# A change to a kernel

A Trainium2 kernel in raw Bass. Each change is traced through the code before it is run; then its result is given, and at the end why.

## The inputs

The reference program's inputs, by name, type and shape:

~~~text
r_bottom_output: float32 [2048, 128]
ids: int32 [2048, 26]
tbl_0: float32 [1250, 128]
tbl_1: float32 [12500, 128]
tbl_2: float32 [1250, 128]
tbl_3: float32 [12500, 128]
tbl_4: float32 [125000, 128]
tbl_5: float32 [1250, 128]
tbl_6: float32 [1000, 128]
tbl_7: float32 [1250, 128]
tbl_8: float32 [12500, 128]
tbl_9: float32 [1250, 128]
tbl_10: float32 [12500, 128]
tbl_11: float32 [12500, 128]
tbl_12: float32 [1250, 128]
tbl_13: float32 [12500, 128]
tbl_14: float32 [1000, 128]
tbl_15: float32 [12500, 128]
tbl_16: float32 [12500, 128]
tbl_17: float32 [1000, 128]
tbl_18: float32 [1250, 128]
tbl_19: float32 [1250, 128]
tbl_20: float32 [1000, 128]
tbl_21: float32 [1000, 128]
tbl_22: float32 [1250, 128]
tbl_23: float32 [1250, 128]
tbl_24: float32 [1250, 128]
tbl_25: float32 [1250, 128]
W_top1: float32 [479, 512]
b_top1: float32 [512]
W_top2: float32 [512, 256]
b_top2: float32 [256]
W_top3: float32 [256, 1]
~~~

## The kernel

This version passes the check below.

~~~python
import concourse.bass as bass
import numpy as np
from concourse import mybir
from contextlib import ExitStack
P = 128
BATCH = 2048
TILES = BATCH // P
D = 128
TABLES = 26
SLOTS = TABLES + 1
PAD = 32
NG = SLOTS - 1
HALF = SLOTS // 2
PAIRS = SLOTS * (SLOTS - 1) // 2
N1, N2 = 512, 256
C1 = N1 // P
PARTS = 2
GATHERED = 16
EXTRA = 2
HOT = TABLES - GATHERED
HOT_BASE = HOT - EXTRA
FOUR = 4
BLOCKS = P // PAD
TILE_COLUMNS = BLOCKS * GATHERED // FOUR
BOTTOM_SLOT = GATHERED + EXTRA
ROWS = 128
RING = 5
TURNED = 2
SHARING = 2
KEPT = 17
STAGES = 5
ONEHOTS = 6
BOTTOMS = 6
PIECE_MAX = 4
BITE = 2
RUNS = 2
THIRDS = [0, 21, 43, 64]
SPLIT_STEPS = 3
GROUPS_PER_BANK = 16
CHUNKS = [min(P, PAIRS - P * c) for c in range(-(-PAIRS // P))]
TAKEN = [8, 9, 9, 10, 9, 10, 9]
GROUPS = len(TAKEN)
STARTS = [sum(TAKEN[:n]) for n in range(GROUPS + 1)]
GROUP_OF = [n for n in range(GROUPS) for _ in range(TAKEN[n])]
WIDE = PAD * max(TAKEN)
UNITS = BLOCKS * TILES
LAST = UNITS - 2 * BLOCKS
THIRD = 2
HOTS = [HOT_BASE] + [HOT] * (GROUPS - 1)
FIRST = [sum(HOTS[:n]) for n in range(GROUPS + 1)]
ORDER = [list(range(HOTS[n])) if n < 2 else list(range(HOT))[::-1] for n in range(GROUPS)]
LOOKUPS = [(n, u) for n in range(GROUPS) for u in ORDER[n]]
LEAD = 4
SIDE = UNITS
STREAM = [0, 1, SIDE] + list(range(2, UNITS))
HEAD_TURNS = {1: 0, 2: 1, 4: SIDE, 6: 2, 7: 3}
TURN_FROM, TURN_TO = 10, UNITS - BLOCKS
BY_DMA = list(range(TURN_FROM, TURN_TO))
DIRECT = [n for n in STREAM if n not in BY_DMA]
NTH = {n: k for order in (DIRECT, BY_DMA) for k, n in enumerate(order)}
MOVED = {n: k + 1 for k, n in enumerate(STREAM)}
JOBS = [(2 * m, 2 * m + 1) for m in range(TILES // 2 - 1)] + [(TILES - 2,), (TILES - 1,)]
JOB_OF = {t: (g, tiles.index(t)) for g, tiles in enumerate(JOBS) for t in tiles}
def fold_rows(k):
    ends = [0] + [-(-(HALF + P * (c + 1)) // NG) for c in range(len(CHUNKS) - 1)] + [HALF + 1]
    return ends[k], ends[k + 1]
def hot_slot(u):
    return BOTTOM_SLOT + 1 + u if u < HOT_BASE else GATHERED + u - HOT_BASE
def pieces(chunks, most):
    return list(range(0, chunks, most)) + [chunks]
def kept(begin, end):
    out = []
    while begin < end:
        stop = min(end, (begin // KEPT + 1) * KEPT)
        out.append((begin, stop, slice(begin % KEPT, begin % KEPT + stop - begin)))
        begin = stop
    return out
def pick(rows):
    order = sorted(range(TABLES), key=lambda f: (rows[f], f))
    return order[:HOT], sorted(order[HOT:])
def features(hot, gathered):
    return [1 + f for f in gathered + hot[HOT_BASE:]] + [0] + [1 + f for f in hot[:HOT_BASE]]
def pair_row(a, b):
    f, g = min(a, b), max(a, b)
    return f * SLOTS - f * (f + 1) // 2 + g - f - 1
def folded_pairs():
    out = []
    for e in range(HALF, HALF + PAIRS):
        r, c = e // NG, e % NG
        if c >= HALF - r:
            out.append((HALF - r, c + 1))
        else:
            out.append((HALF + r, HALF + 1 + r + c))
    return out
def build(nc, table, rows_in, side_in, hot_ids, hot_tables, bottom_t, w1, b1, w2, row_vecs, out):
    fp32, fp32r, i16, i32 = mybir.dt.float32, mybir.dt.float32r, mybir.dt.int16, mybir.dt.int32
    ALU = mybir.AluOpType
    ACT = mybir.ActivationFunctionType
    HC = [t.shape[1] // D for t in hot_tables]
    HC_MAX = max(HC)
    PIECE = [pieces(c, PIECE_MAX) for c in HC]
    BITES = [pieces(c, BITE) for c in HC]
    FIRST_PIECE = [sum(len(p) - 1 for p in PIECE[:u]) for u in range(HOT + 1)]
    PIECE_OF = [(u, h) for u in range(HOT) for h in range(len(PIECE[u]) - 1)]
    ASKED = [(i, u, h) for i, (n, u) in enumerate(LOOKUPS) for h in range(len(BITES[u]) - 1)]
    FIRST_ASKED = [sum(1 for i, u, h in ASKED if LOOKUPS[i][0] < n) for n in range(GROUPS)]
    ASKED_AT = {(i, h): p for p, (i, u, h) in enumerate(ASKED)}
    LATE_PIECES = list(range(FIRST_PIECE[HOT_BASE], FIRST_PIECE[HOT]))
    PER_STEP = -(-len(LATE_PIECES) // SPLIT_STEPS)
    PRODUCTS = [[PARTS * sum(HC[u] for u in order[:k]) for k in range(len(order) + 1)] for order in ORDER]
    with ExitStack() as ctx:
        def sb(name, shape, dt=fp32):
            return ctx.enter_context(nc.sbuf_tensor(name, shape, dt))
        def ps(name, shape, dt=fp32):
            return ctx.enter_context(nc.psum_tensor(name, shape, dt))
        def sem(name):
            return ctx.enter_context(nc.semaphore(name))
        ident = sb("ident", [P, P])
        rows_sb = sb("rows_sb", [P, (TILES + 1) * TILE_COLUMNS], i32)
        side_sb = sb("side_sb", [P, 2 * FOUR], i32)
        idx = rows_sb[:, TILE_COLUMNS:(TILES + 1) * TILE_COLUMNS]
        X = sb("X", [P, RING, BLOCKS, D])
        planes = sb("planes", [P, TURNED, BLOCKS, 2, D], i16)
        turned = sb("turned", [P, TURNED, 2 * BLOCKS, P], i16)
        XT = sb("XT", [P, KEPT, PAD, SLOTS])
        ids_wide = sb("ids_wide", [ROWS, HOT, WIDE], i16)
        row_number = sb("row_number", [P, HC_MAX], i16)
        row_value = sb("row_value", [P, HC_MAX])
        minus_number = sb("minus_number", [P, HC_MAX], i16)
        minus_value = sb("minus_value", [P, HC_MAX])
        stage_sb = sb("stage_sb", [ROWS, STAGES * PIECE_MAX * D])
        stage = [stage_sb[:, PIECE_MAX * D * s:PIECE_MAX * D * (s + 1)] for s in range(STAGES)]
        tab = [sb(f"tab{u}", [ROWS, PARTS, HC[u] * D], fp32r) for u in range(HOT)]
        onehot = [sb(f"onehot{s}", [ROWS, BITE, WIDE], fp32r) for s in range(ONEHOTS)]
        bottomT = sb("bottomT", [P, BOTTOMS, P])
        Z = sb("Z", [P, NG, PAD])
        side = Z[:].rearrange("p g f -> p (g f)")[:, 0:FOUR * D].rearrange("p (k d) -> p k d", k=FOUR)
        folded = sb("folded", [P, HALF + 1, NG])
        fill_mask = sb("fill_mask", [P, HALF - 1, HALF - 1])
        w1_sb = sb("w1_sb", [P, len(CHUNKS) + 1, N1])
        w2_sb = sb("w2_sb", [P, C1, N2])
        b1_sb = sb("b1_sb", [P, C1])
        vec_sb = sb("vec_sb", [P, 2, N2])
        h1T = stage_sb[:, 0:C1 * 2 * P].rearrange("p (c s) -> p c s", c=C1)
        zt_at = [C1 * 2 * P + len(CHUNKS) * 2 * P * s for s in range(3)]
        ZT = [stage_sb[:, zt_at[s]:zt_at[s + 1]].rearrange("p (c t s) -> p c t s", t=2, s=P) for s in range(2)]
        h2 = sb("h2", [P, N2])
        y = sb("y", [P, TILES])
        distance = turned[:].rearrange("p s k r -> p (s k r)").bitcast(fp32)[:, 0:WIDE]
        xt_ps = ps("xt_ps", [P, 512])
        gram_ps = ps("gram_ps", [P, 2, 512])
        hot_ps = [ps(f"hot_ps{b}", [P, 512]) for b in range(2)]
        zt_ps = ps("zt_ps", [P, 512])
        h2_ps = ps("h2_ps", [P, 512])
        h1_ps = ps("h1_ps", [P, 512])
        rows_head_in = sem("rows_head_in")
        rows_loaded = sem("rows_loaded")
        side_loaded = sem("side_loaded")
        idx_head_ready = sem("idx_head_ready")
        idx_ready = sem("idx_ready")
        side_ready = sem("side_ready")
        side_gathered = sem("side_gathered")
        gathered = [sem(f"gathered{g}") for g in range(RING)]
        ids_first_in = sem("ids_first_in")
        ids_low_in = sem("ids_low_in")
        ids_high_in = sem("ids_high_in")
        stage_in = [sem(f"stage_in{s}") for s in range(STAGES)]
        bottom_in = [sem(f"bottom_in{s}") for s in range(BOTTOMS // 2)]
        w1_in = sem("w1_in")
        w2_in = sem("w2_in")
        b1_in = sem("b1_in")
        vecs_in = sem("vecs_in")
        ident_zero = sem("ident_zero")
        ident_ready = sem("ident_ready")
        mask_ones = sem("mask_ones")
        mask_ready = sem("mask_ready")
        rows_counted = sem("rows_counted")
        row_values = sem("row_values")
        minus_counted = sem("minus_counted")
        minus_values = sem("minus_values")
        distance_ready = sem("distance_ready")
        onehot_shared = sem("onehot_shared")
        pads_zero = sem("pads_zero")
        zt_pads_zero = sem("zt_pads_zero")
        part0 = sem("part0")
        part1 = sem("part1")
        onehot_ready = sem("onehot_ready")
        piece_used = sem("piece_used")
        hot_full = sem("hot_full")
        hot_placed = sem("hot_placed")
        bottom_placed = sem("bottom_placed")
        planes_ready = sem("planes_ready")
        xt_full = sem("xt_full")
        turned_in = [sem(f"turned_in{s}") for s in range(TURNED)]
        xt_moved = sem("xt_moved")
        gram_full = sem("gram_full")
        z_ready = sem("z_ready")
        last_copied = sem("last_copied")
        last_folded = sem("last_folded")
        last_turned = sem("last_turned")
        last_moved = sem("last_moved")
        folded_high = sem("folded_high")
        folded_all = sem("folded_all")
        zt_full = sem("zt_full")
        zt_moved = sem("zt_moved")
        h1_full = sem("h1_full")
        h1_moved = sem("h1_moved")
        h2_full = sem("h2_full")
        h2_moved = sem("h2_moved")
        prod_done = sem("prod_done")
        y_out = sem("y_out")
        block = ctx.enter_context(nc.Block())
        def wait(eng, s, value):
            if value > 0:
                eng.wait_ge(s, value)
        def hot_bank(i):
            if i < FIRST[THIRD]:
                return hot_ps[i % 2]
            return (hot_ps[0], hot_ps[1], xt_ps)[(i - FIRST[THIRD]) % 3]
        def width(n):
            return PAD * TAKEN[n]
        def last_bank(c):
            return (zt_ps, gram_ps[:, 0, :], gram_ps[:, 1, :])[c]
        def h2_half(t):
            return h2_ps[:, N2 * (t % 2):N2 * (t % 2 + 1)]
        def h1_bank(g, c):
            if g < len(JOBS) - 1:
                return h1_ps[:, 2 * P * (c % 2):2 * P * (c % 2) + P * len(JOBS[g])]
            return (h1_ps, hot_ps[0], hot_ps[1], xt_ps)[c][:, 0:P]
        def slice_of(b, begin=0, end=RUNS):
            n = GROUP_OF[b] + 1
            if n == GROUPS:
                return n, 0, 0
            at = RUNS * (b - STARTS[n - 1])
            slices = RUNS * TAKEN[n - 1]
            return n, PRODUCTS[n][-1] * (at + begin) // slices, PRODUCTS[n][-1] * (at + end) // slices
        def ended(b):
            n, low, high = slice_of(b)
            return [FIRST[n] + k for k in range(HOTS[n % GROUPS]) if low < PRODUCTS[n % GROUPS][k + 1] <= high]
        def placed_in(b):
            early = STARTS[GROUP_OF[b] + 2] - KEPT if GROUP_OF[b] + 2 <= GROUPS else 0
            if b < early:
                return []
            if b == early:
                return [i for k in range(STARTS[GROUP_OF[b]], b + 1) for i in ended(k)]
            return ended(b)
        def pieces_ended(b):
            n, low, high = slice_of(b)
            return [ASKED_AT[FIRST[n] + k, h] for k, u in enumerate(ORDER[n % GROUPS]) for h in range(len(BITES[u]) - 1)
                    if low < PRODUCTS[n % GROUPS][k] + PARTS * BITES[u][h + 1] <= high]
        def is_shared(p):
            i, u, h = ASKED[p]
            return LOOKUPS[i][0] < SHARING and h == 1 and i > 0
        def shared_until(p):
            return sum(1 for k in range(p) if is_shared(k))
        def is_last(p):
            i, u, h = ASKED[p]
            return h == len(BITES[u]) - 2
        def asked_of(q):
            u, k = PIECE_OF[q]
            return [ASKED_AT[u, h] for h in range(len(BITES[u]) - 1) if PIECE[u][k] <= BITES[u][h] < PIECE[u][k + 1]]
        def wait_bottom(eng, t):
            eng.wait_ge(bottom_in[t // 2 % 3], 16 * (t // BOTTOMS + 1))
        @block.sync
        def _(sp):
            LOW = HOT // 2
            def turn(n):
                k = NTH[n]
                if k == 0:
                    sp.wait_ge(onehot_shared, shared_until(len(ASKED)))
                sp.wait_ge(planes_ready, k + 1)
                if k >= TURNED:
                    sp.wait_ge(xt_moved, MOVED[BY_DMA[k - TURNED]])
                sp.dma_start_transpose(turned[:, k % TURNED, :, :], planes[:, k % TURNED, :, :, :].rearrange("p k h d -> p (k h d)")
                                       ).then_inc(turned_in[k % TURNED], 16)
            def load_low_ids(n):
                sp.wait_ge(onehot_ready, ASKED_AT[FIRST[n - 1] + LOW, 0])
                if n <= SHARING:
                    sp.wait_ge(onehot_shared, shared_until(ASKED_AT[FIRST[n - 1] + LOW, 0]))
                sp.dma_start(ids_wide[:, 0:LOW, 0:width(n)],
                             hot_ids[n:n + 1, 0:LOW, 0:width(n)].to_broadcast([ROWS, LOW, width(n)])
                             ).then_inc(ids_low_in, 16)
            def load_high_ids(n):
                wait(sp, onehot_ready, ASKED_AT[FIRST[n], 0])
                if 0 < n <= SHARING:
                    sp.wait_ge(onehot_shared, shared_until(ASKED_AT[FIRST[n], 0]))
                sp.dma_start(ids_wide[:, LOW:HOTS[n], 0:width(n)],
                             hot_ids[n:n + 1, LOW:HOTS[n], 0:width(n)].to_broadcast([ROWS, HOTS[n] - LOW, width(n)])
                             ).then_inc(ids_high_in, 16)
            def load_piece(q):
                u, h = PIECE_OF[q]
                begin, end = PIECE[u][h], PIECE[u][h + 1]
                wait(sp, part1, q - STAGES + 1)
                sp.dma_start(stage[q % STAGES][:, 0:D * (end - begin)], hot_tables[u][:, D * begin:D * end]
                             ).then_inc(stage_in[q % STAGES], 16)
            def load_bottom(k):
                slot = k % (BOTTOMS // 2)
                if k >= BOTTOMS // 2:
                    sp.wait_ge(h1_full, C1 * (k - BOTTOMS // 2 + 1))
                    sp.wait_ge(bottom_placed, 2 * (k - BOTTOMS // 2 + 1))
                sp.dma_start(bottomT[:, 2 * slot:2 * slot + 2, :], bottom_t[:, 2 * k:2 * k + 2, :]
                             ).then_inc(bottom_in[slot], 16)
            sp.dma_start(rows_sb[:, 0:2 * TILE_COLUMNS], rows_in[:, 0:2 * TILE_COLUMNS]).then_inc(rows_head_in, 16)
            sp.dma_start(side_sb[:], side_in).then_inc(side_loaded, 16)
            for q in range(STAGES):
                load_piece(q)
            sp.dma_start(rows_sb[:, 2 * TILE_COLUMNS:], rows_in[:, 2 * TILE_COLUMNS:]).then_inc(rows_loaded, 16)
            load_high_ids(0)
            for q in range(STAGES, FIRST_PIECE[HOT_BASE]):
                load_piece(q)
            sp.dma_start(b1_sb[:], b1).then_inc(b1_in, 16)
            load_bottom(0)
            load_low_ids(1)
            for q in LATE_PIECES[0:PER_STEP]:
                load_piece(q)
            load_high_ids(1)
            for q in LATE_PIECES[PER_STEP:]:
                load_piece(q)
            load_bottom(1)
            load_bottom(2)
            sp.dma_start(w1_sb[:], w1).then_inc(w1_in, 16)
            sp.dma_start(w2_sb[:], w2).then_inc(w2_in, 16)
            sp.dma_start(vec_sb[:], row_vecs.to_broadcast([P, 2, N2])).then_inc(vecs_in, 16)
            for b in range(LAST):
                n = GROUP_OF[b]
                if b == STARTS[n + 1] - 3 and n + 2 < GROUPS:
                    load_low_ids(n + 2)
                if b == STARTS[n] and 0 < n < GROUPS - 1:
                    load_high_ids(n + 1)
                if b + LEAD in BY_DMA:
                    turn(b + LEAD)
                k = b // (2 * BLOCKS) + 1
                if b % (2 * BLOCKS) == 3 and BOTTOMS // 2 <= k < TILES // 2:
                    load_bottom(k)
            sp.wait_ge(prod_done, TILES)
            sp.dma_start(out, y[:]).then_inc(y_out, 16)
            sp.wait_ge(y_out, 16)
        @block.gpsimd
        def _(pool):
            pool.memset(ident[:], 0.0).then_inc(ident_zero, 1)
            pool.wait_ge(ident_zero, 1)
            pool.affine_select(out=ident[:], in_=ident[:], compare_op=ALU.not_equal, fill=1.0, base=0,
                               pattern=[[-1, P]], channel_multiplier=1).then_inc(ident_ready, 1)
            pool.iota(row_number[:], pattern=[[ROWS, HC_MAX]], base=0, channel_multiplier=1
                      ).then_inc(rows_counted, 1)
            pool.iota(minus_number[:], pattern=[[-ROWS, HC_MAX]], base=0, channel_multiplier=-1
                      ).then_inc(minus_counted, 1)
            pool.memset(fill_mask[:], 1.0).then_inc(mask_ones, 1)
            pool.wait_ge(mask_ones, 1)
            pool.affine_select(out=fill_mask[:], in_=fill_mask[:], compare_op=ALU.is_ge, fill=0.0,
                               base=HALF - 2, pattern=[[-1, HALF - 1], [-1, HALF - 1]], channel_multiplier=0
                               ).then_inc(mask_ready, 1)
            pool.wait_ge(idx_head_ready, 1)
            for n in STREAM:
                if n == BLOCKS:
                    pool.wait_ge(idx_ready, 1)
                if n == SIDE:
                    pool.wait_ge(side_ready, 1)
                    for k in range(FOUR):
                        pool.indirect_dma_start(side[:, k, :], None, table,
                                                bass.IndirectOffsetOnAxis(side_sb[:, k:k + 1], 0)
                                                ).then_inc(side_gathered, 16)
                    continue
                before = n - RING
                if before >= 0 and before in BY_DMA:
                    pool.wait_ge(planes_ready, NTH[before] + 1)
                elif before >= 0:
                    pool.wait_ge(xt_full, NTH[before] + 1)
                for k in range(FOUR):
                    column = FOUR * n + k
                    pool.indirect_dma_start(X[:, n % RING, k, :], None, table,
                                            bass.IndirectOffsetOnAxis(idx[:, column:column + 1], 0)
                                            ).then_inc(gathered[n % RING], 16)
        @block.tensor
        def _(pe):
            def transposes(n):
                if n not in DIRECT:
                    return
                if n == SIDE:
                    pe.wait_ge(side_gathered, 16 * FOUR)
                else:
                    pe.wait_ge(gathered[n % RING], 16 * FOUR * (n // RING + 1))
                if NTH[n] > 0:
                    pe.wait_ge(xt_moved, MOVED[DIRECT[NTH[n] - 1]])
                for k in range(FOUR):
                    rows = side[:, k, :] if n == SIDE else X[:, n % RING, k, :]
                    mm = pe.transpose(xt_ps[:, P * k:P * (k + 1)], rows, ident[:])
                mm.then_inc(xt_full, 1)
            def gram_wait(b):
                t, j = b // BLOCKS, b % BLOCKS
                n = GROUP_OF[b]
                if b == 0:
                    pe.wait_ge(pads_zero, 1)
                pe.wait_ge(xt_moved, max(MOVED[b], MOVED[SIDE]))
                if b == STARTS[n]:
                    pe.wait_ge(hot_placed, FIRST[n + 1])
                if j == 0:
                    pe.wait_ge(bottom_placed, t + 1)
                    wait(pe, z_ready, t)
            def strips(b, begin, end):
                if begin == 0:
                    gram_wait(b)
                if begin < PAD < end:
                    gram_wait(b + 1)
                for k in range(begin, end):
                    at_block, pos = b + k // PAD, PAD * (b % BLOCKS) + k
                    group, q = pos // 4, pos % 4
                    at = NG * (group % GROUPS_PER_BANK)
                    sample = XT[:, at_block % KEPT, k % PAD, :]
                    mm = pe.matmul(gram_ps[PAD * q:PAD * q + SLOTS, group // GROUPS_PER_BANK, at:at + NG],
                                   sample, sample[:, 1:SLOTS], start=True, stop=True)
                if begin < PAD <= end or end == 2 * PAD:
                    mm.then_inc(gram_full, 2 if begin < PAD and end == 2 * PAD else 1)
            def lookups(n, begin, end):
                for at in range(begin, end):
                    k = sum(1 for p in PRODUCTS[n][1:] if p <= at)
                    i, u = FIRST[n] + k, ORDER[n][k]
                    c, part = (at - PRODUCTS[n][k]) // PARTS, (at - PRODUCTS[n][k]) % PARTS
                    if at == PRODUCTS[n][k]:
                        wait(pe, hot_placed, i - (1 if i < FIRST[THIRD] + 2 else 2))
                    h = sum(1 for begin in BITES[u][1:] if begin <= c)
                    p = ASKED_AT[i, h]
                    if part == 0 and c == BITES[u][h]:
                        if n <= 1 and c in PIECE[u]:
                            pe.wait_ge(part0, FIRST_PIECE[u] + PIECE[u].index(c) + 1)
                            pe.wait_ge(part1, FIRST_PIECE[u] + PIECE[u].index(c) + 1)
                        pe.wait_ge(onehot_ready, p + 1)
                        if is_shared(p):
                            pe.wait_ge(onehot_shared, shared_until(p + 1))
                    mm = pe.matmul(hot_bank(i)[:, 0:width(n)], tab[u][:, part, D * c:D * (c + 1)],
                                   onehot[p % ONEHOTS][:, c - BITES[u][h], 0:width(n)],
                                   start=(c == 0 and part == 0), stop=(c == HC[u] - 1 and part == PARTS - 1))
                    if at + 1 == PRODUCTS[n][k + 1]:
                        mm.then_inc(hot_full, 1)
                    elif part == PARTS - 1 and c + 1 == BITES[u][h + 1]:
                        mm.then_inc(piece_used, 1)
            def z_transposes(t):
                if t == 0:
                    pe.wait_ge(zt_pads_zero, 1)
                pe.wait_ge(folded_all, t + 1)
                wait(pe, zt_moved, t)
                pairs = folded[:].rearrange("p r c -> p (r c)")[:, HALF:HALF + PAIRS]
                for c, k in enumerate(CHUNKS):
                    mm = pe.transpose(zt_ps[0:k, P * c:P * (c + 1)], pairs[:, P * c:P * c + k], ident[:])
                mm.then_inc(zt_full, 1)
            def layer1(g, c):
                tiles = JOBS[g]
                count = len(tiles)
                if c == 0:
                    if g == 0:
                        pe.wait_ge(w1_in, 16)
                    pe.wait_ge(zt_moved, tiles[-1] + 1)
                    wait_bottom(pe, tiles[0])
                if c % 2 == 0:
                    wait(pe, h1_moved, C1 * g + c)
                bottom = tiles[0] % BOTTOMS
                pe.matmul(h1_bank(g, c), w1_sb[:, len(CHUNKS), P * c:P * (c + 1)],
                          bottomT[:, bottom:bottom + count, :], start=True, stop=False)
                for j, k in enumerate(CHUNKS):
                    mm = pe.matmul(h1_bank(g, c), w1_sb[0:k, j, P * c:P * (c + 1)],
                                   ZT[g % 2][0:k, j, 0:count, :], start=False, stop=(j == len(CHUNKS) - 1))
                mm.then_inc(h1_full, 1)
            def bottoms_last(begin, end):
                g = len(JOBS) - 1
                wait_bottom(pe, TILES - 1)
                pe.wait_ge(h1_moved, C1 * g)
                pe.wait_ge(hot_placed, len(LOOKUPS))
                if end == C1:
                    pe.wait_ge(xt_moved, len(STREAM))
                for c in range(begin, end):
                    pe.matmul(h1_bank(g, c), w1_sb[:, len(CHUNKS), P * c:P * (c + 1)],
                              bottomT[:, (TILES - 1) % BOTTOMS, :], start=True, stop=False)
            def z_transpose_last(c):
                k = CHUNKS[c]
                pe.wait_ge(last_folded, c + 1)
                if c == 0:
                    pe.wait_ge(zt_moved, TILES - 1)
                pairs = folded[:].rearrange("p r c -> p (r c)")[:, HALF:HALF + PAIRS]
                pe.transpose(last_bank(c)[0:k, 0:P], pairs[:, P * c:P * c + k], ident[:]).then_inc(last_turned, 1)
            def layer1_last(c, j):
                g = len(JOBS) - 1
                k = CHUNKS[j]
                if c == 0:
                    pe.wait_ge(last_moved, j + 1)
                mm = pe.matmul(h1_bank(g, c), w1_sb[0:k, j, P * c:P * (c + 1)], ZT[g % 2][0:k, j, 0, :],
                               start=False, stop=(j == len(CHUNKS) - 1))
                if j == len(CHUNKS) - 1:
                    mm.then_inc(h1_full, 1)
            def layer2(t, begin=0, end=C1):
                g = JOB_OF[t][0]
                if t == 0:
                    pe.wait_ge(w2_in, 16)
                if begin == 0 and (t % 2 == 0 or t >= TILES - 2):
                    wait(pe, h2_moved, t)
                for c in range(begin, end):
                    pe.wait_ge(h1_moved, C1 * g + c + 1)
                    mm = pe.matmul(h2_half(t), h1T[:, c, P * (t % 2):P * (t % 2 + 1)], w2_sb[:, c, :],
                                   start=(c == 0), stop=(c == C1 - 1))
                if end == C1 and t >= TILES - 2:
                    mm.then_inc(h2_full, 1)
                elif end == C1 and t % 2 == 1:
                    mm.then_inc(h2_full, 2)
            def pair(b):
                t, j = b // BLOCKS, b % BLOCKS
                g = t // 2 - 1
                layers = g >= 0 and (t % 2 == 1 or j > 0)
                early = b + LEAD < TURN_FROM
                lookups(*slice_of(b))
                strips(b, THIRDS[0], THIRDS[1])
                if layers and t % 2 == 0:
                    layer1(g, 0)
                    layer1(g, 1)
                elif layers and j == 0:
                    layer1(g, 2)
                    layer1(g, 3)
                elif layers:
                    layer2(2 * g)
                    layer2(2 * g + 1)
                else:
                    lookups(*slice_of(b + 1, 0, 1))
                if early:
                    transposes(b + LEAD)
                strips(b, THIRDS[1], THIRDS[2])
                lookups(*slice_of(b + 1, 0 if layers else 1, RUNS))
                strips(b, THIRDS[2], THIRDS[3])
                if j == 0 and t > 0:
                    z_transposes(t - 1)
                if early:
                    transposes(b + 1 + LEAD)
            def last_blocks():
                b, t = LAST, TILES - 2
                pe.wait_ge(hot_placed, 1 + max(i for i in range(len(LOOKUPS)) if hot_bank(i) is xt_ps))
                strips(b, THIRDS[0], THIRDS[1])
                transposes(b + 4)
                strips(b, THIRDS[1], THIRDS[2])
                z_transposes(t - 1)
                strips(b, THIRDS[2], THIRDS[3])
                layer1(len(JOBS) - 3, 0)
                layer1(len(JOBS) - 3, 1)
                b += 2
                strips(b, THIRDS[0], THIRDS[1])
                transposes(b + 3)
                strips(b, THIRDS[1], THIRDS[2])
                layer1(len(JOBS) - 3, 2)
                layer1(len(JOBS) - 3, 3)
                strips(b, THIRDS[2], THIRDS[3])
                transposes(b + 4)
                layer2(t - 2)
                layer2(t - 1)
                b, t = LAST + BLOCKS, TILES - 1
                strips(b, THIRDS[0], THIRDS[1])
                z_transposes(t - 1)
                strips(b, THIRDS[1], THIRDS[2])
                layer1(len(JOBS) - 2, 0)
                layer1(len(JOBS) - 2, 1)
                strips(b, THIRDS[2], THIRDS[3])
                transposes(b + 3)
                layer1(len(JOBS) - 2, 2)
                strips(b + 2, 0, PAD)
                layer1(len(JOBS) - 2, 3)
                bottoms_last(0, C1 - 1)
                strips(b + 3, 0, PAD)
                layer2(t - 1, 0, C1 - 1)
                z_transpose_last(0)
                layer2(t - 1, C1 - 1, C1)
                z_transpose_last(1)
                bottoms_last(C1 - 1, C1)
                for c in range(C1):
                    layer1_last(c, 0)
                z_transpose_last(2)
                for c in range(C1):
                    for j in range(1, len(CHUNKS)):
                        layer1_last(c, j)
                layer2(t)
            pe.wait_ge(ident_ready, 1)
            for u in range(HOT_BASE):
                lookups(0, PRODUCTS[0][u], PRODUCTS[0][u + 1])
                if u in HEAD_TURNS:
                    transposes(HEAD_TURNS[u])
            for b in range(0, LAST, 2):
                pair(b)
            last_blocks()
        def move_direct(eng, copy, b):
            eng.wait_ge(xt_full, NTH[b] + 1)
            if b == SIDE:
                copy(XT[:, 0:2 * BLOCKS, :, GATHERED:GATHERED + EXTRA],
                     xt_ps[:].rearrange("d (k b s) -> d b s k", k=EXTRA, s=PAD)).then_inc(xt_moved, 1)
                return
            wait(eng, gram_full, b - KEPT + 1)
            copy(XT[:, b % KEPT, :, 0:GATHERED].rearrange("d s (k f) -> d s k f", f=FOUR),
                 xt_ps[:].rearrange("d (k s f) -> d s k f", s=PAD, f=FOUR)).then_inc(xt_moved, 1)
        def move_turned(eng, copy, b):
            slot = NTH[b] % TURNED
            words = XT[:].bitcast(i16).rearrange("d b s (f h) -> d b s f h", h=2)
            eng.wait_ge(turned_in[slot], 16 * (NTH[b] // TURNED + 1))
            wait(eng, gram_full, b - KEPT + 1)
            for h in range(2):
                moved = copy(words[:, b % KEPT, :, 0:GATHERED, h].rearrange("d s (k f) -> d s k f", f=FOUR),
                             turned[:, slot, h::2, :].rearrange("d k (s f) -> d s k f", f=FOUR))
            moved.then_inc(xt_moved, 1)
        @block.vector
        def _(dve):
            def one_hot(p):
                if p >= len(ASKED):
                    return
                i, u, h = ASKED[p]
                n = LOOKUPS[i][0]
                if p == 0:
                    dve.wait_ge(ids_first_in, 16)
                k = i - FIRST[n]
                if h == 0 and k == (1 if n == 0 else 0):
                    dve.wait_ge(ids_low_in, 16 * (n + 1))
                if k == HOT // 2 and h == 0:
                    dve.wait_ge(ids_high_in, 16 * (n + 1))
                before = p - ONEHOTS
                if before >= 0 and is_last(before):
                    dve.wait_ge(hot_full, ASKED[before][0] + 1)
                elif before >= 0:
                    dve.wait_ge(piece_used, sum(1 for k in range(before + 1) if not is_last(k)))
                for c in range(BITES[u][h], BITES[u][h + 1] - (1 if is_shared(p) else 0)):
                    compared = dve.tensor_scalar(onehot[p % ONEHOTS][:, c - BITES[u][h], 0:width(n)],
                                                 ids_wide[:, k, 0:width(n)], row_value[:, c:c + 1], None, ALU.is_equal)
                compared.then_inc(onehot_ready, 1)
            def z_transpose(t):
                dve.wait_ge(gram_full, BLOCKS * (t + 1))
                wait(dve, folded_all, t)
                dve.transpose(Z[:].rearrange("p g (b m) -> p g b m", b=2),
                              gram_ps[:, :, 0:NG * GROUPS_PER_BANK].rearrange("p b (m g) -> p g b m", g=NG)
                              ).then_inc(z_ready, 1)
            def fold(t):
                dve.wait_ge(z_ready, t + 1)
                wait(dve, zt_full, t)
                dve.tensor_copy(folded[:], Z[:, :, HALF::-1].rearrange("p g f -> p f g")).then_inc(folded_high, 1)
                dve.wait_ge(folded_high, t + 1)
                first = PAD * (HALF - 1) + HALF + 1 + PAD + 1
                low = Z[:].rearrange("p g f -> p (g f)")[:, first:first + (PAD + 1) * (HALF - 1)]
                dve.copy_predicated(folded[:, 1:HALF, 0:HALF - 1], fill_mask[:].bitcast(i32),
                                    low.rearrange("p (r c) -> p r c", c=PAD + 1)[:, :, 0:HALF - 1]
                                    ).then_inc(folded_all, 1)
            def fold_last(k):
                begin, end = fold_rows(k)
                if k == 0:
                    dve.wait_ge(z_ready, TILES)
                    dve.wait_ge(zt_full, TILES - 1)
                dve.tensor_copy(folded[:, begin:end, :],
                                Z[:, :, HALF::-1].rearrange("p g f -> p f g")[:, begin:end, :]).then_inc(last_copied, 1)
                dve.wait_ge(last_copied, k + 1)
                first = PAD * (HALF - 1) + HALF + 1 + PAD + 1
                low = Z[:].rearrange("p g f -> p (g f)")[:, first:first + (PAD + 1) * (HALF - 1)]
                low = low.rearrange("p (r c) -> p r c", c=PAD + 1)
                r, e = max(begin, 1), min(end, HALF)
                dve.copy_predicated(folded[:, r:e, 0:HALF - 1], fill_mask[:, r - 1:e - 1, :].bitcast(i32),
                                    low[:, r - 1:e - 1, 0:HALF - 1]).then_inc(last_folded, 1)
            def move_zt(t):
                g, at = JOB_OF[t]
                dve.wait_ge(zt_full, t + 1)
                if t == 0:
                    dve.wait_ge(part1, FIRST_PIECE[HOT])
                wait(dve, h1_full, C1 * (g - 1))
                dve.tensor_copy(ZT[g % 2][:, :, at, :],
                                zt_ps[:, 0:len(CHUNKS) * P].rearrange("p (c s) -> p c s", s=P)).then_inc(zt_moved, 1)
            def layer3(t):
                if t == 0:
                    dve.wait_ge(vecs_in, 16)
                dve.wait_ge(h2_full, t + 1 if t >= TILES - 2 else t + 2 - t % 2)
                wait(dve, prod_done, t)
                dve.tensor_tensor(h2[:], h2_half(t), vec_sb[:, 0, :], ALU.add).then_inc(h2_moved, 1)
                dve.wait_ge(h2_moved, t + 1)
                dve.scalar_tensor_tensor(h2[:], h2[:], 0.0, vec_sb[:, 1, :], ALU.max, ALU.mult,
                                         accum_out=y[:, t:t + 1]).then_inc(prod_done, 1)
            def split_second(q):
                u, h = PIECE_OF[q]
                at = slice(D * PIECE[u][h], D * PIECE[u][h + 1])
                dve.wait_ge(part0, q + 1)
                dve.tensor_tensor(tab[u][:, 1, at], stage[q % STAGES][:, 0:at.stop - at.start], tab[u][:, 0, at],
                                  ALU.subtract).then_inc(part1, 1)
            def step(b):
                t, j = b // BLOCKS, b % BLOCKS
                if j == 0 and t > 0:
                    z_transpose(t - 1)
                if j == 2 and 0 < t < TILES - 2:
                    move_zt(t - 1)
                freed = pieces_ended(b)
                for p in freed[:1]:
                    one_hot(p + ONEHOTS)
                if 3 <= t < TILES - 2 and t % 2 == 1 and j == 3:
                    layer3(t - 3)
                for p in freed[1:]:
                    one_hot(p + ONEHOTS)
                if j == 0 and t > 0:
                    fold(t - 1)
                for q in LATE_PIECES[PER_STEP * b:PER_STEP * (b + 1)]:
                    split_second(q)
                if t >= 4 and t % 2 == 0 and j == 0:
                    if t == TILES - 2:
                        move_zt(t - 1)
                    layer3(t - 3)
                if t == TILES - 1 and j == 0:
                    move_zt(t - 1)
                    layer3(t - 3)
                    layer3(t - 2)
            chunks = idx.rearrange("p (t c) -> p t c", t=TILES)
            starts = rows_sb[:, 0:TILE_COLUMNS].rearrange("p (t c) -> p t c", t=1)
            dve.wait_ge(rows_head_in, 16)
            dve.tensor_tensor(chunks[:, 0:1, :], chunks[:, 0:1, :], starts, ALU.add).then_inc(idx_head_ready, 1)
            dve.wait_ge(rows_counted, 1)
            dve.tensor_copy(row_value[:], row_number[:]).then_inc(row_values, 1)
            dve.wait_ge(minus_counted, 1)
            dve.tensor_copy(minus_value[:], minus_number[:]).then_inc(minus_values, 1)
            dve.wait_ge(row_values, 1)
            for q in range(FIRST_PIECE[HOT_BASE]):
                if q == FIRST_PIECE[1]:
                    dve.wait_ge(side_loaded, 16)
                    dve.tensor_tensor(side_sb[:, 0:FOUR], side_sb[:, 0:FOUR], side_sb[:, FOUR:2 * FOUR], ALU.add
                                      ).then_inc(side_ready, 1)
                    dve.wait_ge(rows_loaded, 16)
                    dve.tensor_tensor(chunks[:, 1:, :], chunks[:, 1:, :],
                                      starts.to_broadcast([P, TILES - 1, TILE_COLUMNS]), ALU.add).then_inc(idx_ready, 1)
                for p in asked_of(q):
                    one_hot(p)
                split_second(q)
            dve.memset(gram_ps[:], 0.0).then_inc(pads_zero, 1)
            dve.wait_ge(mask_ready, 1)
            for p in range(FIRST_ASKED[1], FIRST_ASKED[1] + ONEHOTS):
                one_hot(p)
            for b in range(TILES * BLOCKS):
                step(b)
            z_transpose(TILES - 1)
            for k in range(len(CHUNKS)):
                fold_last(k)
            layer3(TILES - 2)
            layer3(TILES - 1)
        @block.scalar
        def _(act):
            def move(n):
                if n in DIRECT:
                    move_direct(act, nc.scalar.copy, n)
                else:
                    move_turned(act, nc.scalar.copy, n)
            def split_words(n):
                if n not in BY_DMA:
                    return
                k = NTH[n]
                act.wait_ge(gathered[n % RING], 16 * FOUR * (n // RING + 1))
                if k >= TURNED:
                    act.wait_ge(turned_in[k % TURNED], 16 * (k // TURNED))
                act.copy(planes[:, k % TURNED, :, :, :],
                         X[:, n % RING, :, :].bitcast(i16).rearrange("p k (d h) -> p k h d", h=2)
                         ).then_inc(planes_ready, 1)
            def place_hot(i):
                n, u = LOOKUPS[i]
                act.wait_ge(hot_full, i + 1)
                wait(act, gram_full, STARTS[n + 1] - KEPT)
                for begin, end, at in kept(STARTS[n], STARTS[n + 1]):
                    columns = slice(PAD * (begin - STARTS[n]), PAD * (end - STARTS[n]))
                    placed = act.copy(XT[:, at, :, hot_slot(u)],
                                      hot_bank(i)[:, columns].rearrange("d (b s) -> d b s", s=PAD))
                placed.then_inc(hot_placed, 1)
            def place_bottom(t):
                if t == TILES:
                    return
                wait(act, gram_full, BLOCKS * (t + 1) - KEPT)
                wait_bottom(act, t)
                bottoms = bottomT[:, t % BOTTOMS, :].rearrange("d (q g) -> d g q", q=4)
                for begin, end, at in kept(BLOCKS * t, BLOCKS * (t + 1)):
                    rows = slice(PAD // 4 * (begin - BLOCKS * t), PAD // 4 * (end - BLOCKS * t))
                    placed = act.copy(XT[:, at, :, BOTTOM_SLOT].rearrange("d b (g q) -> d (b g) q", q=4), bottoms[:, rows, :])
                placed.then_inc(bottom_placed, 1)
            def relu(g, c):
                tiles = JOBS[g]
                act.wait_ge(h1_full, C1 * g + (c + 1 if g == len(JOBS) - 1 else c - c % 2 + 2))
                if c == 0:
                    wait(act, h2_full, tiles[0] if len(tiles) == 2 else tiles[0] - 1)
                if g == 0 and c == 0:
                    act.wait_ge(part1, FIRST_PIECE[HOT])
                at = P * (tiles[0] % 2)
                act.activation(h1T[:, c, at:at + P * len(tiles)], h1_bank(g, c), ACT.Relu,
                               bias=b1_sb[:, c:c + 1]).then_inc(h1_moved, 1)
            def split_first(q):
                u, h = PIECE_OF[q]
                at = slice(D * PIECE[u][h], D * PIECE[u][h + 1])
                act.wait_ge(stage_in[q % STAGES], 16 * (q // STAGES + 1))
                act.copy(tab[u][:, 0, at], stage[q % STAGES][:, 0:at.stop - at.start]).then_inc(part0, 1)
            def relus(t, j):
                g = t // 2 - 1
                if g < 0 or t >= TILES - 2:
                    return
                if t % 2 == 0 and j == 3:
                    relu(g, 0)
                    relu(g, 1)
                if t % 2 == 1 and j == 1:
                    relu(g, 2)
                    relu(g, 3)
            def step(b):
                t, j = b // BLOCKS, b % BLOCKS
                relus(t, j)
                placed = placed_in(b)
                for i in placed[:1]:
                    if i not in ended(b):
                        place_hot(i)
                split_words(b + LEAD)
                for i in placed[1:]:
                    if i not in ended(b):
                        place_hot(i)
                for p in pieces_ended(b):
                    if is_last(p) and ASKED[p][0] in placed:
                        place_hot(ASKED[p][0])
                    one_hot_share(p + ONEHOTS)
                if j == 2:
                    place_bottom(t + 1)
                for q in LATE_PIECES[PER_STEP * b:PER_STEP * (b + 1)]:
                    split_first(q)
                if b + LEAD < TURN_FROM:
                    move(b + LEAD)
                if b + LEAD - 1 in BY_DMA:
                    move(b + LEAD - 1)
            def last_blocks():
                b = LAST
                for n in range(b + LEAD - 1, TURN_TO):
                    move(n)
                place_bottom(TILES - 1)
                move(b + 4)
                relu(len(JOBS) - 3, 0)
                relu(len(JOBS) - 3, 1)
                move(b + 5)
                relu(len(JOBS) - 3, 2)
                relu(len(JOBS) - 3, 3)
                move(b + 6)
                relu(len(JOBS) - 2, 0)
                relu(len(JOBS) - 2, 1)
                move(b + 7)
                relu(len(JOBS) - 2, 2)
                relu(len(JOBS) - 2, 3)
                for k in range(len(CHUNKS)):
                    act.wait_ge(last_turned, k + 1)
                    act.copy(ZT[(len(JOBS) - 1) % 2][0:CHUNKS[k], k, 0, :], last_bank(k)[0:CHUNKS[k], 0:P]
                             ).then_inc(last_moved, 1)
                for c in range(C1):
                    relu(len(JOBS) - 1, c)
            LOW = HOT // 2
            act.dma_start(ids_wide[:, 0:1, 0:width(0)], hot_ids[0:1, 0:1, 0:width(0)].to_broadcast([ROWS, 1, width(0)])
                          ).then_inc(ids_first_in, 16)
            act.dma_start(ids_wide[:, 1:LOW, 0:width(0)],
                          hot_ids[0:1, 1:LOW, 0:width(0)].to_broadcast([ROWS, LOW - 1, width(0)])
                          ).then_inc(ids_low_in, 16)
            act.memzero(zt_ps[:]).then_inc(zt_pads_zero, 1)
            def one_hot_share(p):
                if p >= len(ASKED) or not is_shared(p):
                    return
                i, u, h = ASKED[p]
                n, c = LOOKUPS[i][0], BITES[u][h + 1] - 1
                if n == 0 and u == 1:
                    act.wait_ge(minus_values, 1)
                if u == (1 if n == 0 else 0):
                    act.wait_ge(ids_low_in, 16 * (n + 1))
                if u == HOT // 2:
                    act.wait_ge(ids_high_in, 16 * (n + 1))
                before = p - ONEHOTS
                if before >= 0 and is_last(before):
                    act.wait_ge(hot_full, ASKED[before][0] + 1)
                elif before >= 0:
                    act.wait_ge(piece_used, sum(1 for k in range(before + 1) if not is_last(k)))
                wait(act, onehot_shared, shared_until(p))
                act.activation(distance[:, 0:width(n)], ids_wide[:, u, 0:width(n)], ACT.Abs, bias=minus_value[:, c:c + 1]
                               ).then_inc(distance_ready, 1)
                act.wait_ge(distance_ready, shared_until(p) + 1)
                act.activation(onehot[p % ONEHOTS][:, c - BITES[u][h], 0:width(n)], distance[:, 0:width(n)], ACT.Relu,
                               bias=1.0, scale=-1.0).then_inc(onehot_shared, 1)
            for u in range(HOT_BASE):
                for q in range(FIRST_PIECE[u], FIRST_PIECE[u + 1]):
                    split_first(q)
                    for p in asked_of(q):
                        one_hot_share(p)
                if u > 0:
                    place_hot(u - 1)
                if u - 1 in HEAD_TURNS:
                    move(HEAD_TURNS[u - 1])
            for p in range(FIRST_ASKED[1], FIRST_ASKED[1] + ONEHOTS - 1):
                one_hot_share(p)
            place_hot(HOT_BASE - 1)
            if HOT_BASE - 1 in HEAD_TURNS:
                move(HEAD_TURNS[HOT_BASE - 1])
            one_hot_share(FIRST_ASKED[1] + ONEHOTS - 1)
            act.wait_ge(b1_in, 16)
            place_bottom(0)
            for b in range(LAST):
                step(b)
            last_blocks()
def kernel(**inputs):
    import numpy as _np
    import concourse.bacc as _bacc
    from concourse import mybir as _mybir
    from concourse.bass_utils import run_bass_kernel_spmd as _run
    tables = [_np.asarray(inputs[f"tbl_{f}"]) for f in range(TABLES)]
    hot, rest = pick([t.shape[0] for t in tables])
    ids = _np.asarray(inputs["ids"])
    pos = _np.arange(P)
    lane = PAD * (pos % 4) + pos // 4
    sample = lane[None, :] * TILES + _np.arange(TILES)[:, None]
    listed = rest + hot[HOT_BASE:]
    begins = _np.cumsum([0] + [tables[f].shape[0] for f in listed])[:-1].astype(_np.int32)
    wanted = ids[sample][:, :, rest].reshape(TILES, BLOCKS, PAD, GATHERED // FOUR, FOUR)
    columns = wanted.transpose(2, 4, 0, 1, 3).reshape(P, TILES * TILE_COLUMNS)
    starts = _np.tile(begins[:GATHERED].reshape(GATHERED // FOUR, FOUR).T, (PAD, BLOCKS))
    side = ids[sample][0:2, :, hot[HOT_BASE:]].transpose(1, 2, 0).reshape(P, FOUR)
    side_starts = _np.tile(_np.repeat(begins[GATHERED:], 2), (P, 1))
    hot_ids = _np.zeros((GROUPS, HOT, WIDE), _np.int16)
    blocks = ids[sample][:, :, hot].reshape(TILES * BLOCKS, PAD, HOT)
    for n in range(GROUPS):
        hot_ids[n, :HOTS[n], :PAD * TAKEN[n]] = blocks[STARTS[n]:STARTS[n + 1]].reshape(-1, HOT).T[ORDER[n]]
    feature = features(hot, rest)
    pairs = [pair_row(feature[a], feature[b]) for a, b in folded_pairs()]
    order = pairs + [0] * (P * len(CHUNKS) - PAIRS) + [PAIRS + d for d in range(D)]
    w1 = _np.asarray(inputs["W_top1"])[order].reshape(len(CHUNKS) + 1, P, N1).transpose(1, 0, 2)
    host = {
        "table": _np.concatenate([tables[f] for f in listed], axis=0),
        "rows": _np.concatenate([starts, columns], axis=1),
        "side": _np.concatenate([side, side_starts], axis=1).astype(_np.int32),
        "hot_ids": hot_ids,
        "bottom_t": _np.asarray(inputs["r_bottom_output"]).reshape(P, TILES, D).transpose(2, 1, 0),
        "w1": w1,
        "b1": _np.asarray(inputs["b_top1"]).reshape(C1, P).T,
        "w2": _np.asarray(inputs["W_top2"]).reshape(C1, P, N2).transpose(1, 0, 2),
        "vecs": _np.stack([_np.asarray(inputs["b_top2"]), _np.asarray(inputs["W_top3"])[:, 0]])[None],
    }
    for u, f in enumerate(hot):
        padded = _np.pad(tables[f], ((0, -tables[f].shape[0] % ROWS), (0, 0)))
        host[f"hot{u}"] = padded.reshape(-1, ROWS, D).transpose(1, 0, 2).reshape(ROWS, -1)
    nc = _bacc.Bacc("TRN2", target_bir_lowering=False, num_devices=1, dynamic_dma_scratch_size=2048)
    arrays, dram = {}, {}
    for name, a in host.items():
        a = _np.ascontiguousarray(a)
        arrays[f"in_{name}_dram"] = a
        dram[name] = nc.dram_tensor(f"in_{name}_dram", a.shape, _mybir.dt.from_np(a.dtype), kind="ExternalInput").ap()
    out = nc.dram_tensor("out_0_dram", (P, TILES), _mybir.dt.float32, kind="ExternalOutput").ap()
    build(nc, dram["table"], dram["rows"], dram["side"], dram["hot_ids"], [dram[f"hot{u}"] for u in range(HOT)],
          dram["bottom_t"], dram["w1"], dram["b1"], dram["w2"], dram["vecs"], out)
    r = _run(nc, [arrays], core_ids=[0])
    return _np.asarray(r.results[0]["out_0_dram"]).reshape(BATCH, 1)
~~~

## The check

Each version is built for the chip and then run in the instruction-level simulator with its race detector on. The run must end, and the outputs must be finite and agree with the reference within bounds. A version can fail by a data race, a semaphore race, a deadlock, NaN or inf, wrong values, a read of memory that it has not written, or a refusal by the build. The simulator fills memory that was never written with NaN and refuses most reads of bytes that still belong to an earlier tile.

## Change 1, to the kernel above

~~~diff
--- before.py
+++ after.py
@@ -506,7 +506,7 @@
                 layers = g >= 0 and (t % 2 == 1 or j > 0)
                 early = b + LEAD < TURN_FROM
                 lookups(*slice_of(b))
-                strips(b, THIRDS[0], THIRDS[1])
+                strips(b, 0, PAD)
                 if layers and t % 2 == 0:
                     layer1(g, 0)
                     layer1(g, 1)
@@ -516,13 +516,10 @@
                 elif layers:
                     layer2(2 * g)
                     layer2(2 * g + 1)
-                else:
-                    lookups(*slice_of(b + 1, 0, 1))
                 if early:
                     transposes(b + LEAD)
-                strips(b, THIRDS[1], THIRDS[2])
-                lookups(*slice_of(b + 1, 0 if layers else 1, RUNS))
-                strips(b, THIRDS[2], THIRDS[3])
+                lookups(*slice_of(b + 1))
+                strips(b + 1, 0, PAD)
                 if j == 0 and t > 0:
                     z_transposes(t - 1)
                 if early:
~~~

### Trace

1. The hunks, in order.
   - Hunk 1: `strips(b, THIRDS[0], THIRDS[1])` (0..21) becomes `strips(b, 0, PAD)` (0..32). It touches `gram_ps`, `XT`, `gram_full` and the waits of `gram_wait`.
   - Hunk 2: the `else` with `lookups(*slice_of(b + 1, 0, 1))` goes. The 21..43 strips, the remaining lookups and the 43..64 strips become `lookups(*slice_of(b + 1))` and `strips(b + 1, 0, PAD)`. It touches the hot banks, `onehot`, `gram_ps`, `piece_used`, `hot_full` and `gram_full`.
   - `last_blocks` still uses `THIRDS`.

2. Are all 64 samples still covered at the same addresses? The second old half ran `at_block = b + k // PAD`, `pos = PAD * (b % BLOCKS) + k` for k = 32..63. For b=2, k=40 that gave block 3, sample 8, pos 104. The new call with b=3, k=8 gives block 3, sample 8, pos 96+8=104. Group 26 is in bank 1, q=0, in both forms. Pairs start on even b, so b and b+1 share a tile. Coverage is the same.

3. Increments of `gram_full`: `if begin < PAD <= end or end == 2 * PAD`. For 0..32 the first clause holds and the amount is 1, because `end` is not 64. Each pair still adds 2: after pair(0) 2, after pair(28) 30, after pair(54) 56. The old first increment sat on k=42; the new one sits on k=31, the last reader of block b. The Trainium skill states that matmuls complete in program order, so count b+1 still means block b has been read. ACT's overwrite of `XT` behind `wait(eng, gram_full, b - KEPT + 1)` stays safe.

4. Waits of `gram_wait`. `strips(b, 0, PAD)` has begin 0, so it calls `gram_wait(b)`; `begin < PAD < end` is false at end 32. The second call has begin 0 and calls `gram_wait(b+1)`. No wait is lost. Odd group starts are 17, 45 and 55. At b+1=17 the wait is `hot_placed >= FIRST[3]` = 28; group 2's products finish in `slice_of(16)`, run at the head of pair(16). At 55 the wait is for all lookups, finished by `slice_of(54)`. `bottom_placed` and `z_ready` apply at j=0 only, hence in the first call.

5. Are lookups run once, in order? `slice_of(b + 1)` defaults to 0..RUNS, the union of the old two pieces; in the layers case it is the old range itself. For b=0, block 1 of group 1 gets products `P*2//16` to `P*4//16`, with P the group's product count, contiguous with block 0. At b+1=55, `slice_of` returns `n, 0, 0` and the loop is empty. No product repeats, so `start` and `stop` stay correct.

6. Could the move of lookups(b+1) ahead of `gram_wait(b+1)` close a cycle? Inside lookups PE waits for `hot_placed`, `onehot_ready`, `onehot_shared` and the parts. ACT's placements wait for `gram_full` at `STARTS[n + 1] - KEPT`. In the passing code `gram_full` was b+1 before the remaining lookups; here it is b+1 too, after `strips(b, 0, PAD)`. The tight case is b=8: `placed_in(8)` is empty and step(9) places from `gram_full` 9. Strips(8) has brought it to 9 before lookups(9), where the removed early half ran at 8. ACT steps 8 and 9 need lookups no later than those of block 9. No cycle.

7. Transposes(b+LEAD) for b=0, 2, 4 now precede all of lookups(b+1). Transpose 4 waits for `xt_moved` from move(3), which ACT makes in its head after `place_hot(7)`. Transpose 6 waits for move(5), in ACT step(1), whose one-hot shares need lookups(1), already run in pair(0). Transpose 8 needs move(7) in step(3), fed by pair(2). All close; ACT's move(b+LEAD) in step(b) comes sooner.

8. Does any PSUM write lean on the displaced `xt_moved` wait? Lookups first use `xt_ps` at i=20, behind `hot_placed` 18. `place_hot(17)` comes in ACT step 7, after move(9) in step 5 on ACT's FIFO queue. This closes by order on ACT. Accumulation groups left open across strips or layers lie in `hot_ps` or `xt_ps`, while grams write `gram_ps`; the early transposes end before `xt_ps` holds lookups. No `first_mm` clears an open group.

9. Layers: layer1 at j=2 waits for `zt_moved`, whose DVE step 4t+2 needs z_transposes from pair(4t) and lookups up to 4t+1, also in that pair. `move_zt` precedes that step's one-hots. Relu at j=3 needs layer1 only, which is before lookups(b+1). Layer2 needs the relus of step 4t+1, fed by pair(4t). These hold.

10. Nothing found breaks order, count or coverage. The riskiest change is lookups(b+1) ahead of the second block's wait; `mm.then_inc(gram_full, ...)` at k=31 releases the ACT placements first. The forecast is a pass.

Verdict before the run: it passes the check (chance of passing: 95 in 100).

### Result

The version passed the check. It also gave the right result on a Trainium2 chip.

## Why change 1 passed

A near version failed with a data race:

~~~text
RaceCondition: Single-core race (core 0)
READ(XT) without proper synchronization with prior op WRITE(XT) which is Activation instruction #139, but this READ is only synchronized with Activation instructions through #135.
Prior Instruction I-7006 : ACT TensorCopy wait:S[gram_full]>=9 out=[dt.float32@XT_set+20:[[14688, 128], [27, 288]]] in=[dt.float32@xt_ps_set:[[512, 128], [1, 288]]]  update:S[hot_placed]++1
Current Instruction I-2624 :  PE Matmult out=[dt.float32@gram_ps_set+208:[[1024, 27], [1, 26]]] in=[dt.float32@XT_set+1:[[14688, 128], [1, 26]], dt.float32@XT_set:[[14688, 128], [1, 27]]] start_tensor_calc=True stop_tensor_calc=True tile_size=(128, 32) tile_position=(0, 0) 
~~~

From that version to this one:

~~~diff
--- before.py
+++ after.py
@@ -520,5 +520,5 @@
                     transposes(b + LEAD)
                 lookups(*slice_of(b + 1))
-                strips(b, PAD, 2 * PAD)
+                strips(b + 1, 0, PAD)
                 if j == 0 and t > 0:
                     z_transposes(t - 1)
~~~

The place most easily broken is the second block's operand wait. `gram_wait(b + 1)` runs in two ways: `if begin < PAD < end`, as the old 21..43 call met it, or `if begin == 0` with the odd block passed as `b`. `strips(b + 1, 0, PAD)` takes the second.

The near version's `strips(b, PAD, 2 * PAD)` has begin 32 and takes neither, so odd blocks lost every wait in `gram_wait`. Odd group starts are 17, 45 and 55. Its message fits block 17: the read is at `XT_set` (17 % 17 = 0), and output offset 208 = 26 * 8 is group 8, position 32, the second block of its tile. The write waits for `gram_full` 9 = 26 - 17, so it places group 2. Offset 20 is slot 20, u=1, lookup 26, in `xt_ps`. Without `pe.wait_ge(hot_placed, FIRST[n + 1])`, here 28, the nearest earlier wait is that of lookup 28, `hot_placed` 26, which leaves out lookup 26.

In this version the wait for 28 precedes the reads. Addresses and increments stay: position 32 * (b % 4) + k is unchanged, and each block adds 1 to `gram_full`. The rule comes from the code and the message: PE must wait for the ACT write it reads.

The trace in hindsight. The forecast was right. Step 4 decided it: both calls begin at 0, so both run `gram_wait`, with 28 awaited at block 17; the near run shows what losing that costs.

Step 8 is false in "Accumulation groups left open across strips or layers lie in hot_ps or xt_ps": `bottoms_last(0, C1 - 1)` also leaves one open in `h1_ps` across `strips(b + 3, 0, PAD)`. Step 9 is false in "Relu at j=3 needs layer1 only": `relu(g, 0)` also waits for `part1` when g is 0 and for `h2_full` when g is above 0. Both are harmless to the verdict.

The pass settles the order doubts of steps 6 and 7 for the simulated run.

To carry over. When a loop is split into calls with other bounds, evaluate each guard that triggers a wait at the new begin and end, and check that every block still reaches its wait, odd group starts included.
